# A change to a kernel

A Trainium2 kernel in raw Bass. Each change is traced through the code before it is run; then its result is given, and at the end why.

## The inputs

From the reference program:

~~~python
kernel_name = 'mk_seq_preln_d1_jaxref_r4_762ed8'
~~~

The reference program's inputs, by name, type and shape:

~~~text
L0_attn_x: float32 [8, 512, 256]
L0_attn_fWin: float32 [256, 1160]
L0_attn_fconvw: float32 [4, 1, 640]
L0_attn_fconvb: float32 [640]
L0_attn_fdtb: float32 [8]
L0_attn_fAlog: float32 [8]
L0_attn_fD: float32 [8]
L0_attn_fnormw: float32 [512]
L0_attn_fWout: float32 [512, 256]
L0_attn_bWin: float32 [256, 1160]
L0_attn_bconvw: float32 [4, 1, 640]
L0_attn_bconvb: float32 [640]
L0_attn_bdtb: float32 [8]
L0_attn_bAlog: float32 [8]
L0_attn_bD: float32 [8]
L0_attn_bnormw: float32 [512]
L0_attn_bWout: float32 [512, 256]
L0_attn_Wo: float32 [512, 256]
L0_attn_bo: float32 [256]
L0_ffn_W: float32 [256, 256]
L0_ffn_b: float32 [256]
L0_ffn_V_r: float32 [256, 32]
L0_ffn_C: float32 [256, 32]
~~~

## The kernel

This version passes the check below. Parts that the changes do not touch are left out, as marked.

~~~python
from contextlib import ExitStack
import concourse.bass as bass
from concourse import mybir
F32 = mybir.dt.float32
F32R = mybir.dt.float32r
BF16 = mybir.dt.bfloat16
ALU = mybir.AluOpType
ACT = mybir.ActivationFunctionType
P = 128
NB, T, D = 8, 512, 256
DI, NS, NH, HP = 512, 64, 8, 64
KW = 4
DPROJ = 2 * DI + 2 * NS + NH
Q = 128
NC = T // Q
KD = D // P
KI = DI // P
RANK = 32
EPS = 1e-5
A_FLOOR = -105.0
FAR = -32768.0
PIECES = 3
COLS = [2 * DI] + [DI + P * t for t in range(KI)] + [P * t for t in range(KI)]
NCONV = 1 + KI
NT = len(COLS)
ORDER = [list(range(NC)), list(reversed(range(NC)))]
BC = ["h0", "h1", "p0", "h2", "h3", "p1", "h4", "h5", "p2", "h6", "h7", "p3"]
WEIGHTS = [f"w{n}" for n in range(2 * KI + 1)]
TOK0, TOK1 = ([f"{d}{n}" for n in ("bt", "x0", "x1", "x2", "x3", "g", "s0", "s1")] for d in range(2))
FFN = ["t0", "t1", "f0", "f1", "t2", "t3", "f2", "f3"]
START = ["a0", "a1", "dtm", "dtt", "0S"] + WEIGHTS[0:KI] + ["0ST"] + WEIGHTS[KI:] + TOK0 + ["0s2", "1S", "1ST"]
LOOP = (TOK1 + ["0ss", "a0", "a1", "1s2", "0o0", "dtm", "0o1", "dtt", "0S", "0ST"]
        + TOK0 + ["1ss", "0s2", "1S", "1o0", "1o1", "1ST"] + FFN)
LAST = TOK1 + ["0ss", "1s2", "0o0", "0o1", "1ss", "1o0", "1o1"] + FFN
assert len(START) % 2 == 0 and len(LOOP) % 2 == 0
def misc_use(phase, it, name):
    if phase == "start":
# ... lines 38 to 44 left out
def build(nc, x, consts, selcol, win, convw, convb, dtb, alog, dskip, normw, woutT, wo, bo, ffT, ffb, vrT, cT, out):
    with ExitStack() as ctx:
        def sb(name, shape, dt=F32):
            return ctx.enter_context(nc.sbuf_tensor(name, shape, dt))
        def sem(name):
            return ctx.enter_context(nc.semaphore(name))
# ... lines 51 to 74 left out
        xin = sb("xin", [P, NC, D])
# ... lines 76 to 83 left out
        NCH = NC * NH
# ... lines 85 to 89 left out
        ss = sb("ss", [P, 2, NC])
# ... lines 91 to 112 left out
        sz = sb("sz", [P, 2, KI, T])
# ... lines 114 to 123 left out
        yg = sb("yg", [P, 2, KI, T])
# ... lines 125 to 127 left out
        NW = DPROJ - NH
# ... lines 129 to 136 left out
        def banks(name, n):
            return [ctx.enter_context(nc.psum_tensor(f"{name}{i}", [P, T], F32)) for i in range(n)]
        pj, sbk, py, mi = banks("pj", 2), banks("sbk", 2), banks("py", 2), banks("mi", 2)
# ... lines 140 to 143 left out
        py_full, py_free = ring("py")
# ... lines 145 to 169 left out
        def alone(eng):
            eng.sem_inc(passed, 1)
        block = ctx.enter_context(nc.Block())
        @block.sync
        def _(sp):
# ... lines 175 to 203 left out
            def copy_c(b, d):
                sp.wait_ge(bc_ready, 2 * b + d + 1)
                for dst in (cc[0:NS, d, :], cc[NS:P, d, :], cz[0:NS, :]):
                    sp.dma_start(dst, bcm[NS:P, d, :]).then_inc(cc_loaded[d], 16)
            def store(phase, it, b, c):
                bank, used = misc_use(phase, it, f"f{c}")
                sp.wait_ge(mi_free[bank], used + 2)
                alone(sp)
                sp.dma_start(out[b, Q * c:Q * c + Q, :], ot[:, c, :]).then_inc(out_stored, 16)
            copy_c(0, 0)
            copy_c(0, 1)
            with sp.Fori(0, NB - 1) as it:
                sp.wait_ge(xres_ready, it + 1)
                alone(sp)
                sp.dma_start(xin[:], x[it + 1].rearrange("(c p) d -> p c d", p=P)).then_inc(x_loaded, 16)
                copy_c(it + 1, 0)
                store("loop", it, it, 0)
                store("loop", it, it, 1)
                copy_c(it + 1, 1)
                store("loop", it, it, 2)
                store("loop", it, it, 3)
            for c in range(NC):
                store("last", 0, NB - 1, c)
            sp.wait_ge(out_stored, 16 * NC * NB + 1)
        @block.tensor
        def _(pe):
            def misc(phase, it, name):
                bank, used = misc_use(phase, it, name)
                pe.wait_ge(mi_free[bank], used + 1)
                return mi[bank], mi_full[bank]
            def fold_weights(uses):
                for n in uses:
                    ps, full = misc("start", 0, f"w{n}")
                    if n < 2 * KI:
                        d, t = divmod(n, KI)
                        for m in range(KD):
                            mm = pe.matmul(ps[:, 0:D], raw_woutT[:, 2 * d + m, P * t:P * t + P], raw_wo[:, 2 * d + m, :],
                                           start=(m == 0), stop=(m == KD - 1))
                    else:
                        for k in range(KD):
                            mm = pe.matmul(ps[:, D * k:D * k + D], raw_vrT[:, P * k:P * k + P], raw_cT, start=True, stop=True)
                    mm.then_inc(full, 1)
            def norm_transposed(phase, it, b):
                pe.wait_ge(xn_ready, NC * b + NC)
                for k in range(KD):
                    ps, full = misc(phase, it, f"a{k}")
                    for c in range(NC):
                        mm = pe.transpose(ps[:, Q * c:Q * c + Q], xn[:, c, P * k:P * k + P], ident)
                    mm.then_inc(full, 1)
            def released(phase, it, name):
                bank, used = misc_use(phase, it, name)
                pe.wait_ge(mi_free[bank], used + 2)
            def wait_xnt(phase, it):
                for k in range(KD):
                    released(phase, it, f"a{k}")
            def three_passes(ps, hi, lo):
                for k in range(KD):
                    pe.matmul(ps[:], hi(k), xnt_hi[:, k, :], start=(k == 0), stop=False)
                    pe.matmul(ps[:], hi(k), xnt_lo[:, k, :], start=False, stop=False)
                    mm = pe.matmul(ps[:], lo(k), xnt_hi[:, k, :], start=False, stop=(k == KD - 1))
                return mm
            def project(b, d, t):
                bank, used = pj_use(b, d, t)
                pe.wait_ge(pj_free[bank], used + 1)
                c0 = COLS[t]
                three_passes(pj[bank], lambda k: w_hi[:, d, k, c0:c0 + P],
                             lambda k: w_lo[:, d, k, c0:c0 + P]).then_inc(pj_full[bank], 1)
            def dt_project(phase, it):
                ps, full = misc(phase, it, "dtm")
                three_passes(ps, lambda k: wdt_hi[:, k, :], lambda k: wdt_lo[:, k, :]).then_inc(full, 1)
            def dt_transposed(phase, it):
                released(phase, it, "dtm")
                ps, full = misc(phase, it, "dtt")
                alone(pe)
                for c in range(NC):
                    mm = pe.transpose(ps[:, 2 * NH * c:2 * NH * (c + 1)], dt_t[:, Q * c:Q * c + Q], ident[0:2 * NH, 0:2 * NH])
                mm.then_inc(full, 1)
            def sums(phase, it, b, d):
                pe.wait_ge(al_ready, 2 * b + d + 1)
                ps, full = misc(phase, it, f"{d}S")
                av = al[:, d].rearrange("p c h -> p (c h)")
                pe.matmul(ps[:, 0:NCH], tri[d], av, start=True, stop=True)
                pe.matmul(ps[:, NCH:2 * NCH], ones, av, start=True, stop=True).then_inc(full, 1)
            def s_transposed(phase, it, b, d):
                pe.wait_ge(spc_ready, 2 * b + d + 1)
                ps, full = misc(phase, it, f"{d}ST")
                alone(pe)
                pb = ps[:, 0:T // 2].bitcast(BF16)
                for c in range(NC):
                    mm = pe.transpose(pb[:, Q * c:Q * c + Q], spc[:, c, :], identb[:])
                mm.then_inc(full, 1)
            def spread(b, d, name):
                bank, used = sb_use(b, d, name)
                pe.wait_ge(sb_free[bank], used + 1)
                n = int(name[1])
                w = sel[:, n, :] if name[0] == "h" else selp[:, 2 * n:2 * n + 2, :]
                mm = pe.matmul(sbk[bank][:], w, st_bf[:, d, :], start=True, stop=(name[0] == "p"))
                if name[0] == "h":
                    mm = pe.matmul(sbk[bank][:], identb[:], hide[:, d, :].unsqueeze(1).broadcast_to([P, NC, Q]),
                                   start=False, stop=True)
                mm.then_inc(sb_full[bank], 1)
# ... lines 305 to 309 left out
            def x_tokens(phase, it, d, j):
                ps, full = misc(phase, it, f"{d}x{j}")
                c = ORDER[d][j]
                for t in range(KI):
                    mm = pe.transpose(ps[:, P * t:P * t + P], xs[:, d, t, Q * c:Q * c + Q], ident)
                mm.then_inc(full, 1)
            def scores(phase, it, b, d):
                pe.wait_ge(cc_loaded[d], 48 * (b + 1))
                ps, full = misc(phase, it, f"{d}g")
                for c in range(NC):
                    mm = pe.matmul(ps[:, Q * c:Q * c + Q], bcm[:, d, Q * c:Q * c + Q], cz[:, Q * c:Q * c + Q],
                                   start=True, stop=True)
                mm.then_inc(full, 1)
            def state(phase, it, b, d, j):
                u = 2 * b + d
                if j == 0:
                    released(phase, it, f"{d}bt")
                pe.wait_ge(xw_ready, (NC - 1) * u + j + 1)
                ps, full = misc(phase, it, f"{d}s{j}")
                heads = xw[:, j, :].rearrange("p (r e q) -> p e r q", e=2, q=HP)
                for half in range(2):
                    mm = pe.matmul(ps[NS * half:NS * half + NS, 0:DI // 2].rearrange("p (r q) -> p r q", q=HP),
                                   btok[:, ORDER[d][j], :], heads[:, half], start=True, stop=True, skip_group_check=True)
                mm.then_inc(full, 1)
# ... lines 334 to 351 left out
            def squares(phase, it, b, d):
                pe.wait_ge(sqsum_ready, 2 * b + d + 1)
                ps, full = misc(phase, it, f"{d}ss")
                for c in range(NC):
                    mm = pe.matmul(ps[:, c:c + 1], sqsum[:, Q * c:Q * c + Q], ones[:, 0:1], start=True, stop=True)
                mm.then_inc(full, 1)
            def mix(phase, it, b, d, half):
                if half == 0:
                    pe.wait_ge(yg_ready, KI * (2 * b + d + 1))
                ps, full = misc(phase, it, f"{d}o{half}")
                for i in range(2):
                    c = 2 * half + i
                    for t in range(KI):
                        mm = pe.matmul(ps[:, D * i:D * i + D], yg[:, d, t, Q * c:Q * c + Q], wc[:, d, t, :],
                                       start=(t == 0), stop=(t == KI - 1))
                mm.then_inc(full, 1)
            def norm2_transposed(phase, it, b, c):
                pe.wait_ge(xn2_ready, NC * b + c + 1)
                ps, full = misc(phase, it, f"t{c}")
                for k in range(KD):
                    mm = pe.transpose(ps[:, P * k:P * k + P], xn2[:, c, P * k:P * k + P], ident)
                mm.then_inc(full, 1)
            def feed(phase, it, c):
                released(phase, it, f"t{c}")
                ps, full = misc(phase, it, f"f{c}")
                for k in range(KD):
                    mm = pe.matmul(ps[:, 0:D], xn2t[:, c % 2, k, :], wff[:, k, :], start=(k == 0), stop=(k == KD - 1))
                mm.then_inc(full, 1)
            def scan_start(phase, it, b, d):
                pe.wait_ge(bc_ready, 2 * b + d + 1)
                b_tokens(phase, it, d)
                pe.wait_ge(xs_ready, KI * (2 * b + d + 1))
                x_tokens(phase, it, d, 0)
                x_tokens(phase, it, d, 1)
                project(b, d, NT - 2)
                x_tokens(phase, it, d, 2)
                x_tokens(phase, it, d, 3)
                project(b, d, NT - 1)
                if d == 0:
                    released(phase, it, "0ST")
                spread(b, d, "h0")
                spread(b, d, "h1")
                scores(phase, it, b, d)
                spread(b, d, "p0")
            def reversed_scan(phase, it, b, nxt):
                more = phase == "loop"
                scan_start(phase, it, b, 1)
                spread(b, 1, "h2")
                state(phase, it, b, 1, 0)
                spread(b, 1, "h3")
                state(phase, it, b, 1, 1)
                squares(phase, it, b, 0)
                spread(b, 1, "p1")
                if more:
                    norm_transposed(phase, it, nxt)
                spread(b, 1, "h4")
                state(phase, it, b, 1, 2)
                mix(phase, it, b, 0, 0)
                if more:
                    wait_xnt(phase, it)
                    dt_project(phase, it)
                    project(nxt, 0, 0)
                outputs(phase, it, b, 1, 0)
                mix(phase, it, b, 0, 1)
                spread(b, 1, "h5")
                spread(b, 1, "p2")
                if more:
                    project(nxt, 0, 1)
                    dt_transposed(phase, it)
                outputs(phase, it, b, 1, 1)
                spread(b, 1, "h6")
                spread(b, 1, "h7")
                if more:
                    project(nxt, 0, 2)
                spread(b, 1, "p3")
                outputs(phase, it, b, 1, 2)
                if more:
                    project(nxt, 0, 3)
                    project(nxt, 0, 4)
                outputs(phase, it, b, 1, 3)
                if more:
                    project(nxt, 0, 5)
                    sums(phase, it, nxt, 0)
                    project(nxt, 0, 6)
                    s_transposed(phase, it, nxt, 0)
            def forward_scan(phase, it, b, last):
                more = phase == "loop"
                scan_start(phase, it, b, 0)
                project(b, 1, 0)
                spread(b, 0, "h2")
                state(phase, it, b, 0, 0)
                spread(b, 0, "h3")
                state(phase, it, b, 0, 1)
                if more:
                    squares(phase, it, last, 1)
                spread(b, 0, "p1")
                spread(b, 0, "h4")
                state(phase, it, b, 0, 2)
                sums(phase, it, b, 1)
                if more:
                    mix(phase, it, last, 1, 0)
                project(b, 1, 1)
                if more:
                    mix(phase, it, last, 1, 1)
                outputs(phase, it, b, 0, 0)
                spread(b, 0, "h5")
                spread(b, 0, "p2")
                s_transposed(phase, it, b, 1)
                outputs(phase, it, b, 0, 1)
                project(b, 1, 2)
                spread(b, 0, "h6")
                spread(b, 0, "h7")
                if more:
                    norm2_transposed(phase, it, last, 0)
                    norm2_transposed(phase, it, last, 1)
                spread(b, 0, "p3")
                project(b, 1, 3)
                outputs(phase, it, b, 0, 2)
                if more:
                    feed(phase, it, 0)
                    feed(phase, it, 1)
# ... lines 473 to 479 left out
                    feed(phase, it, 2)
                    feed(phase, it, 3)
                project(b, 1, 6)
                released(phase, it, "1ST")
            pe.wait_ge(c_loaded, 16 * 4)
            norm_transposed("start", 0, 0)
            wait_xnt("start", 0)
# ... lines 487 to 496 left out
            fold_weights(range(KI))
            s_transposed("start", 0, 0, 0)
            fold_weights(range(KI, 2 * KI + 1))
            pe.wait_ge(w_lo_ready[1], KD)
            forward_scan("start", 0, 0, None)
            with pe.Fori(0, NB - 1) as it:
                reversed_scan("loop", it, it, it + 1)
# ... lines 504 to 515 left out
        def _(act):
            def misc(phase, it, name):
                bank, used = misc_use(phase, it, name)
                act.wait_ge(mi_full[bank], used + 1)
                return mi[bank], mi_free[bank]
# ... lines 521 to 530 left out
            def fold_weights(uses):
                for n in uses:
                    d, t = divmod(n, KI)
                    ps, free = misc("start", 0, f"w{n}")
                    nc.scalar.activation(wc[:, d, t, :], ps[:, 0:D], ACT.Copy, scale=nw[:, d, t:t + 1]).then_inc(free, 1)
            def norm_high(phase, it):
                for k in range(KD):
                    ps, _ = misc(phase, it, f"a{k}")
                    nc.scalar.activation(xnt_hi[:, k, :], ps[:], ACT.Copy).then_inc(xnt_hi_ready, 1)
# ... lines 540 to 544 left out
            def soft_exp(b):
                act.wait_ge(na_ready, b + 1)
                nc.scalar.activation(e[:], na[:], ACT.Exp).then_inc(e_ready, 1)
# ... lines 548 to 550 left out
            def s_pieces(phase, it, d):
                ps, free = misc(phase, it, f"{d}ST")
                nc.scalar.activation(st_bf[:, d, :], ps[:, 0:T // 2].bitcast(BF16), ACT.Copy).then_inc(free, 1)
            def conv_start(b, d, t):
                bank, used = pj_use(b, d, t)
                u = 2 * b + d
                if t == 0 and not (isinstance(b, int) and b == d == 0):
                    act.wait_ge(xs_ready, KI * u)
                act.wait_ge(pj_full[bank], used + 1)
                nc.scalar.activation(xc[:, t, :], pj[bank][:], ACT.Identity, bias=cb[:, d, t:t + 1],
                                     scale=cw[:, d, t, KW - 1:KW]).then_inc(conv_first, 1)
# ... lines 562 to 568 left out
            def gate(b, d, t):
                bank, used = pj_use(b, d, t)
                act.wait_ge(pj_full[bank], used + 1)
                nc.scalar.activation(sz[:, d, t - NCONV, :], pj[bank][:], ACT.Silu).then_inc(pj_free[bank], 1)
# ... lines 573 to 595 left out
            def norm2(phase, it, c):
                ps, free = misc(phase, it, f"t{c}")
                nc.scalar.activation(xn2t[:, c % 2], ps[:, 0:D].rearrange("p (k n) -> p k n", k=KD), ACT.Copy).then_inc(free, 1)
            def spreads(b, d, *names):
                for name in names:
                    spread(b, d, name)
            def conv_ends(b, d, *tiles):
                for t in tiles:
                    conv_end(b, d, t)
            def gates(b, d, *tiles):
                for t in tiles:
                    gate(b, d, t)
            def scan_start(phase, it, b, d):
                b_tokens(phase, it, d)
                gates(b, d, NT - 2, NT - 1)
                decays(b, d)
                spreads(b, d, "h0", "h1", "p0")
            def reversed_scan(phase, it, b, nxt):
                more = phase == "loop"
                scan_start(phase, it, b, 1)
                spreads(b, 1, "h2", "h3", "p1")
                if more:
                    norm_high(phase, it)
                spreads(b, 1, "h4")
                if more:
                    dt_bias(phase, it)
                    conv_start(nxt, 0, 0)
                spreads(b, 1, "h5", "p2")
                if more:
                    conv_start(nxt, 0, 1)
                spreads(b, 1, "h6")
                if more:
                    soft_exp(nxt)
                spreads(b, 1, "h7")
                if more:
                    conv_start(nxt, 0, 2)
                spreads(b, 1, "p3")
                if more:
                    soft_log(nxt)
                    conv_start(nxt, 0, 3)
                    conv_ends(nxt, 0, 0, 1, 2)
                    conv_start(nxt, 0, 4)
                    conv_ends(nxt, 0, 3, 4)
                    gates(nxt, 0, 5, 6)
                    s_pieces(phase, it, 0)
            def forward_scan(phase, it, b):
                more = phase == "loop"
                scan_start(phase, it, b, 0)
                conv_start(b, 1, 0)
                spreads(b, 0, "h2", "h3", "p1", "h4")
                conv_start(b, 1, 1)
                spreads(b, 0, "h5", "p2")
                s_pieces(phase, it, 1)
                conv_start(b, 1, 2)
                spreads(b, 0, "h6", "h7")
                if more:
                    norm2(phase, it, 0)
                    norm2(phase, it, 1)
                spreads(b, 0, "p3")
                conv_start(b, 1, 3)
                conv_ends(b, 1, 0, 1, 2)
                conv_start(b, 1, 4)
                conv_ends(b, 1, 3, 4)
                if more:
                    norm2(phase, it, 2)
                    norm2(phase, it, 3)
                gates(b, 1, 5, 6)
            split_high(0)
            split_dt_high()
            norm_high("start", 0)
# ... lines 666 to 677 left out
            fold_weights(range(KI))
            s_pieces("start", 0, 0)
            fold_weights(range(KI, 2 * KI))
            forward_scan("start", 0, 0)
            with act.Fori(0, NB - 1) as it:
                reversed_scan("loop", it, it, it + 1)
                forward_scan("loop", it, it + 1)
# ... lines 685 to 688 left out
        def _(dve):
# ... lines 690 to 694 left out
            def misc(phase, it, name):
                bank, used = misc_use(phase, it, name)
                dve.wait_ge(mi_full[bank], used + 1)
                return mi[bank], mi_free[bank]
# ... lines 699 to 743 left out
            def norm_low(phase, it, b):
                for k in range(KD):
                    ps, free = misc(phase, it, f"a{k}")
                    dve.wait_ge(xnt_hi_ready, KD * b + k + 1)
                    dve.tensor_tensor(xnt_lo[:, k, :], ps[:], xnt_hi[:, k, :].bitcast(F32), ALU.subtract).then_inc(free, 1)
            def soft_in(phase, it, b):
                ps, free = misc(phase, it, "dtt")
                dve.tensor_copy(v[:].rearrange("p c n -> p (c n)"), ps[:, 0:2 * NCH]).then_inc(free, 1)
                bank, used = misc_use(phase, it, "dtt")
                dve.wait_ge(free, used + 2)
                dve.scalar_tensor_tensor(na[:], v[:], -1.0, v[:], ALU.mult, ALU.min).then_inc(na_ready, 1)
# ... lines 755 to 771 left out
            def dt_values(b, d):
                u = 2 * b + d
                cols = slice(NH * d, NH * d + NH)
                dve.wait_ge(r_ready, b + 1)
                dve.scalar_tensor_tensor(dt[:, d], v[:, :, cols], 0.0, r3[:, :, cols], ALU.max, ALU.add).then_inc(fin_step, 1)
                dve.wait_ge(fin_step, 2 * u + 1)
                dve.tensor_tensor(adt[:, d], dt[:, d], abc[:, :, cols], ALU.mult).then_inc(fin_step, 1)
                dve.wait_ge(fin_step, 2 * u + 2)
                dve.tensor_scalar(al[:, d], adt[:, d], A_FLOOR, None, ALU.max).then_inc(al_ready, 1)
            def s_values(phase, it, b, d):
                ps, free = misc(phase, it, f"{d}S")
                _, used = misc_use(phase, it, f"{d}S")
                dve.tensor_copy(s_all[:, d].rearrange("p s c h -> p (s c h)"), ps[:, 0:2 * NCH]).then_inc(free, 1)
                dve.wait_ge(free, used + 2)
                s, end = (s_all[:, d, i].rearrange("p c h -> p (c h)") for i in range(2))
                dve.tensor_scalar(neg_s[:, d], s, -1.0, None, ALU.mult).then_inc(s_ready, 1)
                dve.tensor_tensor(wd[:, d], end, s, ALU.subtract).then_inc(wd_ready, 1)
# ... lines 789 to 800 left out
            def x_tokens(phase, it, d, j):
                ps, free = misc(phase, it, f"{d}x{j}")
                c = ORDER[d][j]
                dve.tensor_tensor(xdt[:, c, :].rearrange("p (h q) -> p h q", h=NH), ps[:].rearrange("p (h q) -> p h q", h=NH),
                                  dt[:, d, c, :].unsqueeze(2).broadcast_to([P, NH, HP]), ALU.mult).then_inc(free, 1)
            def scores(phase, it, b, d):
                ps, free = misc(phase, it, f"{d}g")
                dve.tensor_copy(gm[:], ps[:]).then_inc(free, 1)
            def weights(phase, it, b, d, h):
                u = 2 * b + d
                if h == 0:
                    bank, used = misc_use(phase, it, f"{d}g")
                    dve.wait_ge(mi_free[bank], used + 2)
                bank, used = sb_use(b, d, f"h{h}")
                dve.wait_ge(sb_free[bank], used + 2)
                dve.tensor_tensor(mx[:, h % 4, :], lx[:, h % 2, :], gm[:], ALU.mult).then_inc(m_ready, 1)
# ... lines 817 to 829 left out
            def outputs(b, d, p):
                u = 2 * b + d
                bank, used = py_use(b, d, p)
                dve.wait_ge(py_full[bank], used + 1)
                dve.scalar_tensor_tensor(yg[:, d, p, :], xs[:, d, p, :], dsk[:, d, p:p + 1], py[bank][:], ALU.mult,
                                         ALU.add).then_inc(py_free[bank], 1)
                dve.wait_ge(py_free[bank], used + 2)
                dve.tensor_tensor(yg[:, d, p, :], yg[:, d, p, :], sz[:, d, p, :], ALU.mult).then_inc(yg_ready, 1)
            def squares(phase, it, d):
                ps, free = misc(phase, it, f"{d}ss")
                dve.tensor_copy(ss[:, d, :], ps[:, 0:NC]).then_inc(free, 1)
            def mix(phase, it, b, d, half):
                ps, free = misc(phase, it, f"{d}o{half}")
                if half == 0:
                    dve.wait_ge(xres_ready, b + 1)
                    dve.wait_ge(rms_ready, 2 * b + d + 1)
                for i in range(2):
                    c = 2 * half + i
                    mm = dve.scalar_tensor_tensor(xres[:, c, :], ps[:, D * i:D * i + D], rms[:, d, c:c + 1], xres[:, c, :],
                                                  ALU.mult, ALU.add)
                mm.then_inc(free, 1)
            def norm2_stats(phase, it, b):
                for half in range(2):
                    bank, used = misc_use(phase, it, f"1o{half}")
                    dve.wait_ge(mi_free[bank], used + 2)
                norm_stats(xres, st2, mv2, ln2_stats, ln2_mv, b)
            def norm2_scale(b):
                dve.wait_ge(ln2_rstd, b + 1)
                norm_scale(xn2, xres, mv2, rstd2, xn2_ready)
            def feed(phase, it, b, c):
                ps, free = misc(phase, it, f"f{c}")
                if c == 0:
                    dve.wait_ge(otb_ready, b + 1)
                dve.tensor_tensor(ot[:, c, :], ps[:, 0:D], ot[:, c, :], ALU.add).then_inc(free, 1)
            def scan_start(phase, it, b, d):
                for j in range(NC):
                    x_tokens(phase, it, d, j)
                scores(phase, it, b, d)
                weights(phase, it, b, d, 0)
                weights(phase, it, b, d, 1)
            def reversed_scan(phase, it, b, nxt):
                more = phase == "loop"
                if more:
                    norm1_stats(nxt)
                scan_start(phase, it, b, 1)
                if more:
                    norm1_scale(nxt)
                state(phase, it, b, 1, 0)
                weights(phase, it, b, 1, 2)
                state(phase, it, b, 1, 1)
                squares(phase, it, 0)
                if more:
                    norm_low(phase, it, nxt)
                weights(phase, it, b, 1, 3)
                state(phase, it, b, 1, 2)
                mix(phase, it, b, 0, 0)
                if more:
                    conv(nxt, 0, 0)
                outputs(b, 1, 0)
                mix(phase, it, b, 0, 1)
                weights(phase, it, b, 1, 4)
                weights(phase, it, b, 1, 5)
                if more:
                    soft_in(phase, it, nxt)
                    conv(nxt, 0, 1)
                outputs(b, 1, 1)
                weights(phase, it, b, 1, 6)
                weights(phase, it, b, 1, 7)
                if more:
                    soft_mid(nxt)
                    conv(nxt, 0, 2)
                outputs(b, 1, 2)
                if more:
                    conv(nxt, 0, 3)
                    soft_out(nxt)
                    dt_values(nxt, 0)
                    conv(nxt, 0, 4)
                outputs(b, 1, 3)
                if more:
                    s_values(phase, it, nxt, 0)
            def forward_scan(phase, it, b, last):
                more = phase == "loop"
                dt_values(b, 1)
                scan_start(phase, it, b, 0)
                state(phase, it, b, 0, 0)
                weights(phase, it, b, 0, 2)
                state(phase, it, b, 0, 1)
                if more:
                    squares(phase, it, 1)
                conv(b, 1, 0)
                weights(phase, it, b, 0, 3)
                state(phase, it, b, 0, 2)
                s_values(phase, it, b, 1)
                if more:
                    mix(phase, it, last, 1, 0)
                conv(b, 1, 1)
                if more:
                    mix(phase, it, last, 1, 1)
                outputs(b, 0, 0)
                if more:
                    norm2_stats(phase, it, last)
                weights(phase, it, b, 0, 4)
                weights(phase, it, b, 0, 5)
                outputs(b, 0, 1)
                conv(b, 1, 2)
                if more:
                    norm2_scale(last)
                weights(phase, it, b, 0, 6)
                weights(phase, it, b, 0, 7)
                conv(b, 1, 3)
                outputs(b, 0, 2)
                if more:
                    feed(phase, it, last, 0)
                    feed(phase, it, last, 1)
                conv(b, 1, 4)
                outputs(b, 0, 3)
                if more:
                    feed(phase, it, last, 2)
                    feed(phase, it, last, 3)
# ... lines 949 to 982 left out
        def _(pool):
# ... lines 984 to 995 left out
            def norm2(b):
                pool.wait_ge(ln2_mv, NC * (b + 1))
                inv_sqrt(mv2[:, :, 1], ve2[:], rstd2[:], 1.0, ln2_ve, ln2_rstd, b)
# ... lines 999 to 1028 left out
            def decayed_c(b, d, p):
                bank, used = sb_use(b, d, f"p{p}")
                pool.wait_ge(sb_free[bank], used + 2)
                if p >= 2:
                    bank, used = py_use(b, d, p - 2)
                    pool.wait_ge(py_full[bank], used + 1)
                pool.tensor_tensor(c2[:, p % 2, :], cc[:, d, :], es[:, p % 2, :], ALU.mult).then_inc(c2_ready, 1)
            def decayed_state(phase, it, b, d, j):
                bank, used = misc_use(phase, it, f"{d}s{j - 1}")
                pool.wait_ge(mi_free[bank], used + 2)
                o = ORDER[d][j] * NH
                pool.tensor_tensor(hs[:].rearrange("p r (e q) -> p (r e) q", e=2),
                                   hst[:, j - 1].rearrange("p r (e q) -> p (r e) q", e=2),
                                   e_end[:, d, o:o + NH].unsqueeze(2).broadcast_to([P, NH, HP]), ALU.mult).then_inc(hs_ready, 1)
            def squares(b, d, tiles):
                u = 2 * b + d
                n = 2 * KI - 2
                for t in tiles:
                    pool.wait_ge(yg_ready, KI * u + t + 1)
                    if t >= 2:
                        pool.wait_ge(sq_step, n * u + 2 * t - 1)
# ... lines 1050 to 1060 left out
            def scan_start(phase, it, b, d):
                for j in range(NC - 1):
                    decayed_x(phase, it, b, d, j)
                decayed_state(phase, it, b, d, 1)
                decayed_c(b, d, 0)
                decayed_state(phase, it, b, d, 2)
            def reversed_scan(phase, it, b, nxt):
                more = phase == "loop"
                if more:
                    norm1(nxt)
                scan_start(phase, it, b, 1)
                root_mean_square(phase, it, b, 0)
                decayed_c(b, 1, 1)
                decayed_c(b, 1, 2)
                decayed_c(b, 1, 3)
                squares(b, 1, range(KI - 1))
                if more:
                    pieces(nxt, 0)
                squares(b, 1, [KI - 1])
            def forward_scan(phase, it, b, last):
                more = phase == "loop"
                scan_start(phase, it, b, 0)
                if more:
                    root_mean_square(phase, it, last, 1)
                decayed_c(b, 0, 1)
                pieces(b, 1)
                if more:
                    norm2(last)
                decayed_c(b, 0, 2)
                if more:
                    result_bias(phase, it, last)
                decayed_c(b, 0, 3)
                if more:
                    pool.wait_ge(xn2_ready, NC * (last + 1))
                    pool.wait_ge(otb_ready, last + 1)
                    keep_x(b)
                squares(b, 0, range(KI))
            pool.wait_ge(setup_done, 1)
            norm1(0)
            pool.wait_ge(setup_done, 2)
# ... lines 1101 to 1112 left out
_DIRS = ("f", "b")
_OUT = ((NB, T, D), "float32")
# ... lines 1115 to 1142 left out
def kernel(**inputs):
# ... lines 1144 to 1148 left out
    ap = {k[3:]: nc.dram_tensor(k, v.shape, mybir.dt.from_np(v.dtype), kind="ExternalInput").ap() for k, v in arrays.items()}
    out = nc.dram_tensor("out", _OUT[0], mybir.dt.from_np(np.dtype(_OUT[1])), kind="ExternalOutput").ap()
# ... lines 1151 to 1157 left out
~~~

## The check

Each version is built for the chip and then run in the instruction-level simulator with its race detector on. The run must end, and the outputs must be finite and agree with the reference within bounds. A version can fail by a data race, a semaphore race, a deadlock, NaN or inf, wrong values, a read of memory that it has not written, or a refusal by the build. The simulator fills memory that was never written with NaN and refuses most reads of bytes that still belong to an earlier tile. The race detector takes semaphore waits and drains, with what follows from them, as order. Queue order serves between TensorE's matmuls and transposes, except in the row-tile case below; on another engine it does not order a compute instruction's write after an earlier compute instruction's read, whatever the distance. It also counts as data races, when nothing orders them, two engines on one PSUM bank and 32-partition quadrant, reads included; two matmuls from different row tiles of one tiling mode into one bank and quadrant; and two Pool instructions in which different Q7 cores both read or both write the same 16 partitions, the cores being counted from each operand's start partition. A wait on an engine's compute instruction covers its earlier compute instructions. Most reads of SBUF or PSUM bytes last written under another tensor's name are refused, padding included.

## Change 1, to the kernel above

~~~diff
--- before.py
+++ after.py
@@ -26,12 +26,12 @@
 ORDER = [list(range(NC)), list(reversed(range(NC)))]
 BC = ["h0", "h1", "p0", "h2", "h3", "p1", "h4", "h5", "p2", "h6", "h7", "p3"]
 WEIGHTS = [f"w{n}" for n in range(2 * KI + 1)]
-TOK0, TOK1 = ([f"{d}{n}" for n in ("bt", "x0", "x1", "x2", "x3", "g", "s0", "s1")] for d in range(2))
 FFN = ["t0", "t1", "f0", "f1", "t2", "t3", "f2", "f3"]
-START = ["a0", "a1", "dtm", "dtt", "0S"] + WEIGHTS[0:KI] + ["0ST"] + WEIGHTS[KI:] + TOK0 + ["0s2", "1S", "1ST"]
-LOOP = (TOK1 + ["0ss", "a0", "a1", "1s2", "0o0", "dtm", "0o1", "dtt", "0S", "0ST"]
-        + TOK0 + ["1ss", "0s2", "1S", "1o0", "1o1", "1ST"] + FFN)
-LAST = TOK1 + ["0ss", "1s2", "0o0", "0o1", "1ss", "1o0", "1o1"] + FFN
+START = (["a0", "a1", "dtm", "dtt", "0S"] + WEIGHTS[0:KI] + ["0ST"] + WEIGHTS[KI:]
+         + ["0bt", "0x0", "0x1", "0x2", "0x3", "0g", "0s0", "0s1", "0s2", "1S", "1ST"])
+LOOP = (["1bt", "1x0", "1x1", "1x2", "1x3", "1g", "a0", "a1", "1s0", "1s1", "dtm", "0ss", "1s2", "0o0", "dtt", "0o1", "0S", "0ST"]
+        + ["0bt", "0x0", "0x1", "0x2", "0x3", "0g", "0s0", "0s1", "1ss", "0s2", "1S", "1o0", "1o1", "1ST"] + FFN)
+LAST = ["1bt", "1x0", "1x1", "1x2", "1x3", "1g", "1s0", "1s1", "0ss", "1s2", "0o0", "0o1", "1ss", "1o0", "1o1"] + FFN
 assert len(START) % 2 == 0 and len(LOOP) % 2 == 0
 def misc_use(phase, it, name):
     if phase == "start":
@@ -210,18 +210,25 @@
                 sp.wait_ge(mi_free[bank], used + 2)
                 alone(sp)
                 sp.dma_start(out[b, Q * c:Q * c + Q, :], ot[:, c, :]).then_inc(out_stored, 16)
+            def load_x(b):
+                sp.wait_ge(xres_ready, b)
+                alone(sp)
+                sp.dma_start(xin[:], x[b].rearrange("(c p) d -> p c d", p=P)).then_inc(x_loaded, 16)
             copy_c(0, 0)
             copy_c(0, 1)
-            with sp.Fori(0, NB - 1) as it:
-                sp.wait_ge(xres_ready, it + 1)
-                alone(sp)
-                sp.dma_start(xin[:], x[it + 1].rearrange("(c p) d -> p c d", p=P)).then_inc(x_loaded, 16)
+            def turn(it, more):
                 copy_c(it + 1, 0)
                 store("loop", it, it, 0)
                 store("loop", it, it, 1)
                 copy_c(it + 1, 1)
+                if more:
+                    load_x(it + 2)
                 store("loop", it, it, 2)
                 store("loop", it, it, 3)
+            load_x(1)
+            with sp.Fori(0, NB - 2) as it:
+                turn(it, True)
+            turn(NB - 2, False)
             for c in range(NC):
                 store("last", 0, NB - 1, c)
             sp.wait_ge(out_stored, 16 * NC * NB + 1)
@@ -256,6 +263,7 @@
             def wait_xnt(phase, it):
                 for k in range(KD):
                     released(phase, it, f"a{k}")
+                alone(pe)
             def three_passes(ps, hi, lo):
                 for k in range(KD):
                     pe.matmul(ps[:], hi(k), xnt_hi[:, k, :], start=(k == 0), stop=False)
@@ -273,6 +281,7 @@
                 three_passes(ps, lambda k: wdt_hi[:, k, :], lambda k: wdt_lo[:, k, :]).then_inc(full, 1)
             def dt_transposed(phase, it):
                 released(phase, it, "dtm")
+                alone(pe)
                 ps, full = misc(phase, it, "dtt")
                 alone(pe)
                 for c in range(NC):
@@ -383,61 +392,64 @@
                 pe.wait_ge(xs_ready, KI * (2 * b + d + 1))
                 x_tokens(phase, it, d, 0)
                 x_tokens(phase, it, d, 1)
-                project(b, d, NT - 2)
+                project(b, d, NT - 1)
                 x_tokens(phase, it, d, 2)
                 x_tokens(phase, it, d, 3)
-                project(b, d, NT - 1)
                 if d == 0:
                     released(phase, it, "0ST")
                 spread(b, d, "h0")
                 spread(b, d, "h1")
-                scores(phase, it, b, d)
-                spread(b, d, "p0")
             def reversed_scan(phase, it, b, nxt):
                 more = phase == "loop"
                 scan_start(phase, it, b, 1)
+                scores(phase, it, b, 1)
+                if more:
+                    norm_transposed(phase, it, nxt)
+                spread(b, 1, "p0")
                 spread(b, 1, "h2")
                 state(phase, it, b, 1, 0)
                 spread(b, 1, "h3")
                 state(phase, it, b, 1, 1)
+                if more:
+                    wait_xnt(phase, it)
+                    dt_project(phase, it)
+                    project(nxt, 0, 0)
                 squares(phase, it, b, 0)
                 spread(b, 1, "p1")
-                if more:
-                    norm_transposed(phase, it, nxt)
                 spread(b, 1, "h4")
                 state(phase, it, b, 1, 2)
                 mix(phase, it, b, 0, 0)
                 if more:
-                    wait_xnt(phase, it)
-                    dt_project(phase, it)
-                    project(nxt, 0, 0)
+                    project(nxt, 0, 1)
                 outputs(phase, it, b, 1, 0)
+                if more:
+                    dt_transposed(phase, it)
                 mix(phase, it, b, 0, 1)
                 spread(b, 1, "h5")
                 spread(b, 1, "p2")
-                if more:
-                    project(nxt, 0, 1)
-                    dt_transposed(phase, it)
                 outputs(phase, it, b, 1, 1)
+                if more:
+                    project(nxt, 0, 2)
                 spread(b, 1, "h6")
                 spread(b, 1, "h7")
-                if more:
-                    project(nxt, 0, 2)
                 spread(b, 1, "p3")
                 outputs(phase, it, b, 1, 2)
                 if more:
                     project(nxt, 0, 3)
+                    sums(phase, it, nxt, 0)
                     project(nxt, 0, 4)
                 outputs(phase, it, b, 1, 3)
                 if more:
                     project(nxt, 0, 5)
-                    sums(phase, it, nxt, 0)
+                    s_transposed(phase, it, nxt, 0)
                     project(nxt, 0, 6)
-                    s_transposed(phase, it, nxt, 0)
+                    project(nxt, 0, 7)
             def forward_scan(phase, it, b, last):
                 more = phase == "loop"
                 scan_start(phase, it, b, 0)
                 project(b, 1, 0)
+                scores(phase, it, b, 0)
+                spread(b, 0, "p0")
                 spread(b, 0, "h2")
                 state(phase, it, b, 0, 0)
                 spread(b, 0, "h3")
@@ -447,13 +459,13 @@
                 spread(b, 0, "p1")
                 spread(b, 0, "h4")
                 state(phase, it, b, 0, 2)
+                project(b, 1, 1)
                 sums(phase, it, b, 1)
                 if more:
                     mix(phase, it, last, 1, 0)
-                project(b, 1, 1)
+                outputs(phase, it, b, 0, 0)
                 if more:
                     mix(phase, it, last, 1, 1)
-                outputs(phase, it, b, 0, 0)
                 spread(b, 0, "h5")
                 spread(b, 0, "p2")
                 s_transposed(phase, it, b, 1)
@@ -461,12 +473,12 @@
                 project(b, 1, 2)
                 spread(b, 0, "h6")
                 spread(b, 0, "h7")
+                spread(b, 0, "p3")
+                outputs(phase, it, b, 0, 2)
                 if more:
                     norm2_transposed(phase, it, last, 0)
                     norm2_transposed(phase, it, last, 1)
-                spread(b, 0, "p3")
                 project(b, 1, 3)
-                outputs(phase, it, b, 0, 2)
                 if more:
                     feed(phase, it, 0)
                     feed(phase, it, 1)
@@ -480,6 +492,7 @@
                     feed(phase, it, 2)
                     feed(phase, it, 3)
                 project(b, 1, 6)
+                project(b, 1, 7)
                 released(phase, it, "1ST")
             pe.wait_ge(c_loaded, 16 * 4)
             norm_transposed("start", 0, 0)
@@ -497,6 +510,7 @@
             fold_weights(range(KI))
             s_transposed("start", 0, 0, 0)
             fold_weights(range(KI, 2 * KI + 1))
+            project(0, 0, NT - 2)
             pe.wait_ge(w_lo_ready[1], KD)
             forward_scan("start", 0, 0, None)
             with pe.Fori(0, NB - 1) as it:
@@ -607,59 +621,56 @@
                     gate(b, d, t)
             def scan_start(phase, it, b, d):
                 b_tokens(phase, it, d)
-                gates(b, d, NT - 2, NT - 1)
+                gates(b, d, NT - 1)
                 decays(b, d)
-                spreads(b, d, "h0", "h1", "p0")
+                spreads(b, d, "h0", "h1")
             def reversed_scan(phase, it, b, nxt):
                 more = phase == "loop"
                 scan_start(phase, it, b, 1)
-                spreads(b, 1, "h2", "h3", "p1")
                 if more:
                     norm_high(phase, it)
-                spreads(b, 1, "h4")
+                spreads(b, 1, "p0", "h2", "h3")
                 if more:
                     dt_bias(phase, it)
                     conv_start(nxt, 0, 0)
+                spreads(b, 1, "p1", "h4")
+                if more:
+                    conv_start(nxt, 0, 1)
+                    soft_exp(nxt)
                 spreads(b, 1, "h5", "p2")
                 if more:
-                    conv_start(nxt, 0, 1)
-                spreads(b, 1, "h6")
-                if more:
-                    soft_exp(nxt)
-                spreads(b, 1, "h7")
-                if more:
                     conv_start(nxt, 0, 2)
-                spreads(b, 1, "p3")
+                spreads(b, 1, "h6", "h7", "p3")
                 if more:
                     soft_log(nxt)
                     conv_start(nxt, 0, 3)
                     conv_ends(nxt, 0, 0, 1, 2)
                     conv_start(nxt, 0, 4)
                     conv_ends(nxt, 0, 3, 4)
-                    gates(nxt, 0, 5, 6)
+                    gates(nxt, 0, 5)
                     s_pieces(phase, it, 0)
+                    gates(nxt, 0, 6, 7)
             def forward_scan(phase, it, b):
                 more = phase == "loop"
                 scan_start(phase, it, b, 0)
                 conv_start(b, 1, 0)
-                spreads(b, 0, "h2", "h3", "p1", "h4")
+                spreads(b, 0, "p0", "h2", "h3", "p1", "h4")
                 conv_start(b, 1, 1)
                 spreads(b, 0, "h5", "p2")
                 s_pieces(phase, it, 1)
                 conv_start(b, 1, 2)
-                spreads(b, 0, "h6", "h7")
+                spreads(b, 0, "h6", "h7", "p3")
                 if more:
                     norm2(phase, it, 0)
                     norm2(phase, it, 1)
-                spreads(b, 0, "p3")
                 conv_start(b, 1, 3)
                 conv_ends(b, 1, 0, 1, 2)
                 conv_start(b, 1, 4)
-                conv_ends(b, 1, 3, 4)
                 if more:
                     norm2(phase, it, 2)
                     norm2(phase, it, 3)
-                gates(b, 1, 5, 6)
+                conv_ends(b, 1, 3, 4)
+                gates(b, 1, 5, 6, 7)
             split_high(0)
             split_dt_high()
             norm_high("start", 0)
@@ -678,6 +689,7 @@
             fold_weights(range(KI))
             s_pieces("start", 0, 0)
             fold_weights(range(KI, 2 * KI))
+            gates(0, 0, 7)
             forward_scan("start", 0, 0)
             with act.Fori(0, NB - 1) as it:
                 reversed_scan("loop", it, it, it + 1)
@@ -833,8 +845,6 @@
                 dve.wait_ge(py_full[bank], used + 1)
                 dve.scalar_tensor_tensor(yg[:, d, p, :], xs[:, d, p, :], dsk[:, d, p:p + 1], py[bank][:], ALU.mult,
                                          ALU.add).then_inc(py_free[bank], 1)
-                dve.wait_ge(py_free[bank], used + 2)
-                dve.tensor_tensor(yg[:, d, p, :], yg[:, d, p, :], sz[:, d, p, :], ALU.mult).then_inc(yg_ready, 1)
             def squares(phase, it, d):
                 ps, free = misc(phase, it, f"{d}ss")
                 dve.tensor_copy(ss[:, d, :], ps[:, 0:NC]).then_inc(free, 1)
@@ -861,88 +871,94 @@
                 if c == 0:
                     dve.wait_ge(otb_ready, b + 1)
                 dve.tensor_tensor(ot[:, c, :], ps[:, 0:D], ot[:, c, :], ALU.add).then_inc(free, 1)
-            def scan_start(phase, it, b, d):
-                for j in range(NC):
+            def tokens(phase, it, d, *chunks):
+                for j in chunks:
                     x_tokens(phase, it, d, j)
-                scores(phase, it, b, d)
-                weights(phase, it, b, d, 0)
-                weights(phase, it, b, d, 1)
             def reversed_scan(phase, it, b, nxt):
                 more = phase == "loop"
+                def w(*heads):
+                    for h in heads:
+                        weights(phase, it, b, 1, h)
                 if more:
                     norm1_stats(nxt)
-                scan_start(phase, it, b, 1)
+                tokens(phase, it, 1, 0, 1)
                 if more:
                     norm1_scale(nxt)
+                tokens(phase, it, 1, 2, 3)
+                scores(phase, it, b, 1)
+                w(0, 1)
+                if more:
+                    norm_low(phase, it, nxt)
                 state(phase, it, b, 1, 0)
-                weights(phase, it, b, 1, 2)
+                w(2)
                 state(phase, it, b, 1, 1)
                 squares(phase, it, 0)
-                if more:
-                    norm_low(phase, it, nxt)
-                weights(phase, it, b, 1, 3)
+                w(3)
                 state(phase, it, b, 1, 2)
+                if more:
+                    conv(nxt, 0, 0)
                 mix(phase, it, b, 0, 0)
-                if more:
-                    conv(nxt, 0, 0)
                 outputs(b, 1, 0)
+                if more:
+                    soft_in(phase, it, nxt)
                 mix(phase, it, b, 0, 1)
-                weights(phase, it, b, 1, 4)
-                weights(phase, it, b, 1, 5)
-                if more:
-                    soft_in(phase, it, nxt)
+                w(4)
+                if more:
                     conv(nxt, 0, 1)
+                w(5)
                 outputs(b, 1, 1)
-                weights(phase, it, b, 1, 6)
-                weights(phase, it, b, 1, 7)
                 if more:
                     soft_mid(nxt)
+                w(6, 7)
+                if more:
                     conv(nxt, 0, 2)
                 outputs(b, 1, 2)
                 if more:
-                    conv(nxt, 0, 3)
                     soft_out(nxt)
                     dt_values(nxt, 0)
+                    conv(nxt, 0, 3)
+                    s_values(phase, it, nxt, 0)
+                outputs(b, 1, 3)
+                if more:
                     conv(nxt, 0, 4)
-                outputs(b, 1, 3)
-                if more:
-                    s_values(phase, it, nxt, 0)
             def forward_scan(phase, it, b, last):
                 more = phase == "loop"
+                def w(*heads):
+                    for h in heads:
+                        weights(phase, it, b, 0, h)
+                tokens(phase, it, 0, *range(NC))
                 dt_values(b, 1)
-                scan_start(phase, it, b, 0)
+                scores(phase, it, b, 0)
+                w(0, 1)
                 state(phase, it, b, 0, 0)
-                weights(phase, it, b, 0, 2)
+                w(2)
                 state(phase, it, b, 0, 1)
                 if more:
                     squares(phase, it, 1)
+                w(3)
+                state(phase, it, b, 0, 2)
                 conv(b, 1, 0)
-                weights(phase, it, b, 0, 3)
-                state(phase, it, b, 0, 2)
                 s_values(phase, it, b, 1)
                 if more:
                     mix(phase, it, last, 1, 0)
+                outputs(b, 0, 0)
+                if more:
+                    mix(phase, it, last, 1, 1)
+                    norm2_stats(phase, it, last)
+                w(4, 5)
                 conv(b, 1, 1)
-                if more:
-                    mix(phase, it, last, 1, 1)
-                outputs(b, 0, 0)
-                if more:
-                    norm2_stats(phase, it, last)
-                weights(phase, it, b, 0, 4)
-                weights(phase, it, b, 0, 5)
                 outputs(b, 0, 1)
+                if more:
+                    norm2_scale(last)
+                w(6, 7)
                 conv(b, 1, 2)
-                if more:
-                    norm2_scale(last)
-                weights(phase, it, b, 0, 6)
-                weights(phase, it, b, 0, 7)
+                outputs(b, 0, 2)
                 conv(b, 1, 3)
-                outputs(b, 0, 2)
                 if more:
                     feed(phase, it, last, 0)
                     feed(phase, it, last, 1)
+                outputs(b, 0, 3)
                 conv(b, 1, 4)
-                outputs(b, 0, 3)
                 if more:
                     feed(phase, it, last, 2)
                     feed(phase, it, last, 3)
@@ -1040,6 +1056,10 @@
                 pool.tensor_tensor(hs[:].rearrange("p r (e q) -> p (r e) q", e=2),
                                    hst[:, j - 1].rearrange("p r (e q) -> p (r e) q", e=2),
                                    e_end[:, d, o:o + NH].unsqueeze(2).broadcast_to([P, NH, HP]), ALU.mult).then_inc(hs_ready, 1)
+            def gate(b, d, p):
+                bank, used = py_use(b, d, p)
+                pool.wait_ge(py_free[bank], used + 2)
+                pool.tensor_tensor(yg[:, d, p, :], yg[:, d, p, :], sz[:, d, p, :], ALU.mult).then_inc(yg_ready, 1)
             def squares(b, d, tiles):
                 u = 2 * b + d
                 n = 2 * KI - 2
@@ -1071,12 +1091,18 @@
                 scan_start(phase, it, b, 1)
                 root_mean_square(phase, it, b, 0)
                 decayed_c(b, 1, 1)
+                gate(b, 1, 0)
                 decayed_c(b, 1, 2)
+                squares(b, 1, [0])
+                gate(b, 1, 1)
                 decayed_c(b, 1, 3)
-                squares(b, 1, range(KI - 1))
+                squares(b, 1, [1])
+                gate(b, 1, 2)
+                squares(b, 1, [2])
                 if more:
                     pieces(nxt, 0)
-                squares(b, 1, [KI - 1])
+                gate(b, 1, 3)
+                squares(b, 1, [3])
             def forward_scan(phase, it, b, last):
                 more = phase == "loop"
                 scan_start(phase, it, b, 0)
@@ -1086,15 +1112,21 @@
                 pieces(b, 1)
                 if more:
                     norm2(last)
+                gate(b, 0, 0)
                 decayed_c(b, 0, 2)
                 if more:
                     result_bias(phase, it, last)
+                gate(b, 0, 1)
                 decayed_c(b, 0, 3)
                 if more:
                     pool.wait_ge(xn2_ready, NC * (last + 1))
                     pool.wait_ge(otb_ready, last + 1)
                     keep_x(b)
-                squares(b, 0, range(KI))
+                squares(b, 0, [0, 1])
+                gate(b, 0, 2)
+                squares(b, 0, [2])
+                gate(b, 0, 3)
+                squares(b, 0, [3])
             pool.wait_ge(setup_done, 1)
             norm1(0)
             pool.wait_ge(setup_done, 2)
~~~

### Trace

1. Inventory.
- Lists: START, LOOP and LAST are respelled, LOOP in a new order (mi banks, mi_full/mi_free counts).
- SP: `load_x(b)`, the Fori cut to NB-2, `turn` peeled (xin, x_loaded, xres_ready).
- PE: extra `alone(pe)`; project 7 moves out of `scan_start`; scores, p0, norm_transposed, dt, sums, mix and outputs are reordered (pj, sbk, py, mi).
- ACT: matching order, plus `gates(0, 0, 7)` at the start.
- DVE: the yg*sz product is removed; tokens, norm_low, conv, dt_values and s_values are moved.
- Pool: new `gate` on yg, sz, py_free and yg_ready; squares are interleaved.

2. Do the mi lists match PE issue? Reversed loop PE order is 1bt, 1x0-1x3, 1g, a0, a1, 1s0, 1s1, dtm, 0ss, 1s2, 0o0, dtt, 0o1, 0S, 0ST: 18 entries, equal to LOOP. Forward is 0bt, 0x0-0x3, 0g, 0s0, 0s1, 1ss, 0s2, 1S, 1o0, 1o1, 1ST (14), then FFN's 8, where t0, t1, f0, f1 are visible and t2, t3 are unseen. The total is 40, even. START has 5+4+1+5+11 = 26. LAST drops a0, a1, dtm, dtt, 0S, 0ST in the same order. The counts agree; the body of `misc_use` is left out.

3. pj ring. NT is 9. PE issues (b,0,8), then (b,1,0..7), then (b,1,8) in the reversed scan_start, then (nxt,0,0..7). Tile order is unchanged, and the start adds project(0,0,7) before forward_scan with ACT's `gates(0, 0, 7)` to match. project(b,1,0) needs (b,0,7) gated, which ACT does at the end of the reversed scan. project(nxt,0,2) needs conv(nxt,0,0), which DVE issues before mix 0o0. project(nxt,0,6) needs conv 4, placed after DVE outputs(b,1,3), and PE outputs 3 precedes project 5. No circle shows there.

4. sbk ring. PE order h0, h1, p0, h2, h3, p1, ... equals BC in both scans. ACT reads h0, h1, norm_high, p0, h2, h3 in reverse and h0, h1, conv_start(b,1,0), p0 forward; PE issues project(b,1,0) before p0.

5. Can the early a0/a1 deadlock? They are LOOP entries 6 and 7; 1s0 (8) needs a0 freed by DVE norm_low. DVE reaches norm_low after tokens, scores and w(0,1), needing only h0 and h1. norm_high follows h0, h1 on ACT. xn_ready comes from norm1_scale after tokens 0 and 1; Pool norm1 is first in its scan. dtm (10) needs 1s0 freed; 1s2 (12) needs dtm freed by ACT dt_bias after h3, and PE issues h3 before state 1. The chain runs forward.

6. Does norm_high overwrite xnt_hi while project(b,1,8) reads it? PE issues that project in scan_start, before norm_transposed. ACT waits mi_full of a0, and matmuls complete in program order by the Trainium skill's TensorE page, so `act.wait_ge(mi_full[bank], used + 1)` covers the reads. norm_low also waits for its a-bank.

7. Middle of the reversed scan. ACT soft_exp now precedes h5 and waits na_ready from soft_in. soft_in needs dtt, which PE issues after outputs(b,1,0). That needs heads 0 and 1 and c2 of p0, all earlier than h5. dtt (14) needs 1s2 (12) freed by DVE state 2; 0o1 (15) needs 0o0 freed. soft_log sits after p3; DVE reaches soft_out after outputs 2, which PE issues before sums(nxt,0). s_values precedes outputs(b,1,3), and Pool pieces(nxt,0) waits only for s_values, before gate 3. It closes.

8. Forward scan. sums follows project 1; 1S (28) needs 1ss freed, 1o0 needs 0s2 freed, and 1o1 needs 1S freed by s_values, all earlier on DVE. DVE outputs 0 stands between the mixes, and PE has the same order. Pool norm2(last) waits for norm2_stats, which needs no later Pool result. DVE's norm2_scale stands after DVE outputs 1, which needs c2 of p1 and, through PE's s_transposed before it, pieces(b,1), both earlier on Pool. ACT runs norm2 2,3 before conv_ends 3,4; t2 needs f0 freed, and DVE feed 0 comes before outputs 3. Part of this PE tail is left out.

9. New Pool gate: is its yg input written? `pool.wait_ge(py_free[bank], used + 2)` waits for DVE's scalar_tensor_tensor, which increments py_free. Is sz written? decayed_c(b,d,0) has already waited for ACT's p0 sbk release, and ACT ran all four gates before p0. All operands are SBUF, legal for Pool, and each has the same 128 partitions, so each Q7 core keeps its own. The following squares tile waits `yg_ready, KI * u + t + 1`.

10. Who protects sz against the next batch? ACT gate(nxt,0,5) waits pj_full of project(nxt,0,5). PE issued mix(b,0,0) earlier, behind `pe.wait_ge(yg_ready, KI * (2 * b + d + 1))`, so Pool's four gate reads are finished. For direction 1, mix(last,1,0) stands before project(b,1,5) in the same way.

11. Who protects yg when DVE rewrites it? Pool squares read it, and DVE's mix waited rms_ready for that direction, downstream of sqsum. PE mix reads precede the new py_full in PE order, including mix(last,1,1) before outputs(b,1,0), and outputs(b,0,0) touches yg[:,0], not the yg[:,1] that mix(last,1,1) still reads.

12. Gate waits against deadlock. Reverse: gate 0 waits for DVE outputs 0, needing c2 0; gate 1 comes after decayed_c 2, gate 2 after decayed_c 3. Gate 3 needs outputs 3, whose c2 is already issued. Forward has the same spacing: gate 2 follows decayed_c 3.

13. SP. load_x(1) waits xres_ready 1. Trip 0 loads x[2] after xres_ready 2, trip 5 loads x[7] after 7, and turn(6, False) loads nothing. x[it+2] is first awaited in the next reversed scan. keep_x(it+1) needs xn2_ready and otb_ready, not stores f2 or f3 of the same trip, so holding SP there is safe. Store totals stay 16*NC*NB.

14. cz is shared. copy_c(b,1) follows ACT conv_ends(b,1,0), after spread p3, and PE scores(b,0) precedes p0. The reverse direction repeats this.

15. dt_values(b,1) after the tokens writes dt[:,1], last read in the previous reversed scan and released through mi_free, PE and later DVE waits. v and r3 are rewritten only in the next reversed scan; al_ready for PE sums comes in time.

16. Weighing: no fault emerges. The riskiest new access is Pool's in-place yg product with sz, closed by the py_free wait, the p0 chain and PE's yg_ready wait. Residual risk lies in the omitted start and tail code. The forecast is that the check is passed.

Verdict before the run: it passes the check (chance of passing: 84 in 100).

### Result

The version passed the check.

## Why change 1 passed

A near version deadlocked:

~~~text
DeadlockException: Deadlock detected!
simulate(): machine quiescent with 23 timeline(s) still parked — deadlock:
  Core 0: PE waits for ACT, ACT waits for PE.
  The program has branches, so an instruction said to be still to come may never run.
  Core 0: PE is stuck at I-622 (Matmult, kernel.py:327): mi_free1 (Sem115) is 16 and must be >= 17. ACT I-1845 (Activation, kernel.py:565) would add 1, but comes 69 instructions after I-3378, where ACT is stuck; 30 more instructions would add to it.
[cut]
~~~

From that version to this one:

~~~diff
--- before.py
+++ after.py
@@ -30,5 +30,5 @@
 START = (["a0", "a1", "dtm", "dtt", "0S"] + WEIGHTS[0:KI] + ["0ST"] + WEIGHTS[KI:]
          + ["0bt", "0x0", "0x1", "0x2", "0x3", "0g", "0s0", "0s1", "0s2", "1S", "1ST"])
-LOOP = (["1bt", "1x0", "1x1", "1x2", "1x3", "a0", "a1", "1g", "1s0", "1s1", "dtm", "0ss", "1s2", "0o0", "dtt", "0o1", "0S", "0ST"]
+LOOP = (["1bt", "1x0", "1x1", "1x2", "1x3", "1g", "a0", "a1", "1s0", "1s1", "dtm", "0ss", "1s2", "0o0", "dtt", "0o1", "0S", "0ST"]
         + ["0bt", "0x0", "0x1", "0x2", "0x3", "0g", "0s0", "0s1", "1ss", "0s2", "1S", "1o0", "1o1", "1ST"] + FFN)
 LAST = ["1bt", "1x0", "1x1", "1x2", "1x3", "1g", "1s0", "1s1", "0ss", "1s2", "0o0", "0o1", "1ss", "1o0", "1o1"] + FFN
@@ -264,4 +264,5 @@
                 for k in range(KD):
                     released(phase, it, f"a{k}")
+                alone(pe)
             def three_passes(ps, hi, lo):
                 for k in range(KD):
@@ -281,4 +282,5 @@
             def dt_transposed(phase, it):
                 released(phase, it, "dtm")
+                alone(pe)
                 ps, full = misc(phase, it, "dtt")
                 alone(pe)
@@ -401,7 +403,7 @@
                 more = phase == "loop"
                 scan_start(phase, it, b, 1)
+                scores(phase, it, b, 1)
                 if more:
                     norm_transposed(phase, it, nxt)
-                scores(phase, it, b, 1)
                 spread(b, 1, "p0")
                 spread(b, 1, "h2")
~~~

The easiest break is the misc ring around `a0`. DVE frees `a0` in `norm_low`, which it runs only after `scores(phase, it, b, 1)`, so it first waits for PE to fill `1g`. In this version PE issues `scores(phase, it, b, 1)` before `norm_transposed(phase, it, nxt)`, and LOOP lists `"1g", "a0", "a1"`. With banks alternating, `1g` needs only `1x2` freed, and DVE frees that in its tokens.

The near version listed `"a0", "a1", "1g"` and issued in that order. Then `1g` shared a bank with `a0`: PE needed `norm_low`, while DVE stood before it waiting for `1g`.

The count fits. START's 26 uses give 13 per bank, so in the first trip bank 1 asks 14 for `1x0`, 15 for `1x2`, 16 for `a0` and 17 for `1g`. The message has `mi_free1` at 16, needing 17.

It names ACT, whose quoted increment is a later one. ACT likely stands at `p0`, which PE issues after scores. That DVE holds the missing release follows from the code, not from the message.

The deciding rule is the code's own: a bank's next use waits for its previous release. `misc_use` is left out; alternation is inferred from the even-length assert and this count.

On a chip. No chip run of this version is shown, and a pass in the simulator leaves that open.

The trace in hindsight. The forecast was right. Step 5 tested the correct place, with step 2's order behind it, but it passed over the deciding dependence. It says DVE reaches `norm_low` "needing only h0 and h1"; DVE's `scores` also waits for `1g` to be full, and that is safe only because `1g` comes before `a0` on PE. Step 2's 18, 14, 40 and 26 recount correctly. Step 7's "waits only for s_values" rests on the unprinted body of `pieces`. Steps 3, 8 and 13 also lean on left-out code (`pj_use`, the PE tail, `keep_x` and `norm1_stats`). The pass settles those doubts for the simulator only.

To carry over. When uses of a rotating bank ring are reordered, find for each use the engine instruction that frees that bank's previous use, and check that this engine does not first wait for the use being placed.
